# A change to a kernel

A Trainium2 kernel in raw Bass. Each change is traced through the code before it is run; then its result is given, and at the end why.

## The inputs

From the reference program:

~~~python
kernel_name = 'mk_gps_d2_gnn_r32_fb1e00'
~~~

The reference program's inputs, by name, type and shape:

~~~text
x: float32 [625, 512]
src: int32 [10000]
dst: int32 [10000]
L0_gnn_t0: float32 [1]
L0_gnn_mw1_0: float32 [512, 1024]
L0_gnn_mb1_0: float32 [1024]
L0_gnn_mlg_0: float32 [1024]
L0_gnn_mlb_0: float32 [1024]
L0_gnn_mw2_0: float32 [1024, 512]
L0_gnn_mb2_0: float32 [512]
L0_gnn_t1: float32 [1]
L0_gnn_mw1_1: float32 [512, 1024]
L0_gnn_mb1_1: float32 [1024]
L0_gnn_mlg_1: float32 [1024]
L0_gnn_mlb_1: float32 [1024]
L0_gnn_mw2_1: float32 [1024, 512]
L0_gnn_mb2_1: float32 [512]
L0_gnn_t2: float32 [1]
L0_gnn_mw1_2: float32 [512, 1024]
L0_gnn_mb1_2: float32 [1024]
L0_gnn_mlg_2: float32 [1024]
L0_gnn_mlb_2: float32 [1024]
L0_gnn_mw2_2: float32 [1024, 512]
L0_gnn_mb2_2: float32 [512]
L0_gnn_lng_1: float32 [512]
L0_gnn_lnb_1: float32 [512]
L0_gnn_lng_2: float32 [512]
L0_gnn_lnb_2: float32 [512]
L0_gnn_cw: float32 [1536, 512]
L0_gnn_cb: float32 [512]
L0_mix_qkv_w: float32 [512, 1536]
L0_mix_qkv_b: float32 [1536]
L0_mix_ln_g: float32 [512]
L0_mix_ln_b: float32 [512]
L0_mix_out_w: float32 [512, 512]
L0_mix_out_b: float32 [512]
L0_ffn_Wg: float32 [512, 8]
L0_ffn_W1: float32 [8, 512, 64]
L0_ffn_b1: float32 [8, 64]
L0_ffn_W2: float32 [8, 64, 512]
L0_ffn_b2: float32 [8, 512]
L1_gnn_W_e: float32 [8, 512, 64]
L1_gnn_W_r: float32 [8, 512, 64]
L1_gnn_a: float32 [8, 320]
L1_mix_W_qkv: float32 [1536, 512]
L1_mix_b_qkv: float32 [1536]
L1_mix_W_out: float32 [512, 512]
L1_mix_b_out: float32 [512]
L1_ffn_Wg: float32 [512, 8]
L1_ffn_bg: float32 [8]
L1_ffn_W1: float32 [8, 512, 64]
L1_ffn_b1: float32 [8, 64]
L1_ffn_W2: float32 [8, 64, 512]
L1_ffn_b2: float32 [8, 512]
L1_ffn_Ws1: float32 [512, 64]
L1_ffn_bs1: float32 [64]
L1_ffn_Ws2: float32 [64, 512]
L1_ffn_bs2: float32 [512]
~~~

## The kernel

This version passes the check below. Parts that the changes do not touch are left out, as marked.

~~~python
from contextlib import ExitStack
import concourse.bass as bass
from concourse import mybir
F32 = mybir.dt.float32
F16 = mybir.dt.float16
F32R = mybir.dt.float32r
I32 = mybir.dt.int32
U32 = mybir.dt.uint32
ALU = mybir.AluOpType
ACT = mybir.ActivationFunctionType
AX_X = mybir.AxisListType.X
RMAX = bass.bass_isa.ReduceOp.max
N, E, D = 625, 10000, 512
P = 125
NT = N // P
ET = E // P
KC = D // 128
HID = 2 * D
HC = HID // 128
H, HD = 8, 64
LAYERS = 3
ONE_HOTS = 8
GATHERS = 4
TABLE = D + 2 * H
HEADROOM = 64.0
ARENA = 40500
HALF = 2 * ((N + 3) // 4)
PACK = 4096.0
CHUNKS = [(0, 3), (3, 6), (6, 10)]
LAG = 3
NO_EDGE = -1e30
LN_EPS = 1e-5
PI = 3.141592653589793
WX = D + HD + H
WIDE = 96
WP = D + WIDE
HW = 4 * WIDE
ROWS = [("mb1_0", HID), ("mb1_1", HID), ("mb1_2", HID), ("mb2_0", D), ("mb2_1", D), ("mb2_2", D),
# ... lines 39 to 41 left out
COLS = [("mlg_0", HC), ("mlb_0", HC), ("mlg_1", HC), ("mlb_1", HC), ("mlg_2", HC), ("mlb_2", HC),
        ("ln_g", KC), ("ln_b", KC), ("q_b", KC), ("k_b", KC), ("a_prd", KC), ("a_difT", KC)]
def offsets(parts):
    at, out = 0, {}
    for name, n in parts:
        out[name] = (at, n)
        at += n
    return out, at
ROW_AT, ROW_LEN = offsets(ROWS)
COL_AT, COL_LEN = offsets(COLS)
# ... lines 52 to 90 left out
def lagged(*steps):
    out = []
    for i in range(NT + len(steps) - 1):
        for n, step in enumerate(steps):
            if 0 <= i - n < NT:
                out += step(i - n) or []
    return out
class PsumRing:
    SLOTS = 4
    def __init__(self, psum, filled, emptied):
        self.psum, self.filled_sem, self.emptied_sem = psum, filled, emptied
        self.place, self.nth, count = {}, [], {"act": 0, "dve": 0}
        for k, (name, who) in enumerate(psum_jobs()):
            count[who] += 1
            self.place[name] = k
            self.nth.append((who, count[who]))
    def slot(self, name):
        return self.psum[self.place[name] % self.SLOTS]
    def claim(self, pe, name):
        k = self.place[name]
        if k >= self.SLOTS:
            who, n = self.nth[k - self.SLOTS]
            pe.wait_ge(self.emptied_sem[who], n)
        return self.slot(name)
    def filled(self, last_matmul):
        last_matmul.then_inc(self.filled_sem, 1)
    def wait_filled(self, eng, name):
        eng.wait_ge(self.filled_sem, self.place[name] + 1)
        return self.slot(name)
    def emptied(self, last_read, name):
        last_read.then_inc(self.emptied_sem[self.nth[self.place[name]][0]], 1)
    def wait_emptied(self, eng, name):
        who, n = self.nth[self.place[name]]
        eng.wait_ge(self.emptied_sem[who], n)
class Steps:
    def __init__(self, eng, sem):
        self.eng, self.sem, self.n = eng, sem, 0
    def did(self, ins):
        ins.then_inc(self.sem, 1)
        self.n += 1
        return self.n
    def wait(self, n=None):
        self.eng.wait_ge(self.sem, self.n if n is None else n)
def build_gps(nc, a, out):
    with ExitStack() as ctx:
        with nc.sbuf_tensor("arena", [128, ARENA], F32) as arena:
            pass
        rounded = {}
        for at, end, name in ((0, 13824, None), (13824, 18944, "ex_low"), (18944, 29184, None),
                              (29184, 34304, "high_0"), (34304, 39424, "high_1"),
                              (39424, ARENA, None)):
            rounded[name] = ctx.enter_context(
                nc.sbuf_tensor(name or f"beneath_{at}", [128, end - at], F32R))
        def sb(name, shape, dt=F32):
            return ctx.enter_context(nc.sbuf_tensor(name, shape, dt))
        signals = {}
        def sig(name):
            if name not in signals:
                signals[name] = ctx.enter_context(nc.semaphore(name))
            return signals[name]
        ps = ctx.enter_context(nc.psum_tensor("ps", [128, 4096], F32))
        ring = PsumRing([ps[:, 1024 * s:1024 * (s + 1)] for s in range(4)], sig("psum_filled"),
                        {"act": sig("scalar_emptied"), "dve": sig("vector_emptied")})
        table = nc.dram_tensor("table", (N, TABLE), F32, kind="Internal").ap()
        pairs = nc.dram_tensor("pairs", (N * N, H), F32, kind="Internal").ap()
# ... lines 156 to 163 left out
        tcol = sb("tcol", [128, LAYERS])
# ... lines 165 to 167 left out
        xn = sb("xn", [P, NT, D])
        xnT = sb("xnT", [128, KC, N])
        def view(at, *shape, parts=128):
            n = 1
            for s in shape:
                n *= s
            v = arena[0:parts, at:at + n]
            if len(shape) == 2:
                v = v.rearrange("p (a b) -> p a b", a=shape[0])
            if len(shape) == 3:
                v = v.rearrange("p (a b c) -> p a b c", a=shape[0], b=shape[1])
            return v
        def sm(k, *shape, parts=P):
            n = 1
            for s in shape:
                n *= s
            v = small[0:parts, 64 * k:64 * k + n]
            return v.rearrange("p (a b) -> p a b", a=shape[0]) if len(shape) == 2 else v
        def col(name, k, lo=0, hi=128):
            at = COL_AT[name][0] + k
            return cols[lo:hi, at:at + 1]
        def row(name, parts=P, lo=0, n=None):
            at, full = ROW_AT[name]
            n = n or full
            return a["rows"][at + lo:at + lo + n].partition_broadcast(parts)
# ... lines 193 to 200 left out
        ex = view(13824, NT, D, parts=P)
        exm = view(16384, NT, D, parts=P)
# ... lines 203 to 211 left out
        high = [high_0, high_1, high_1]
        ex_low, exm_low = low[:, 0], low[:, 1]
# ... lines 214 to 230 left out
        kv = view(11776, H * (HD + 1) + WIDE - HD - 1)
        qk = view(18944, NT, 2 * D, parts=P)
        kf = qk
        th = view(24064, NT, 2 * D, parts=P)
        qf = view(29184, NT, 2 * D, parts=P)
        q2 = view(34304, NT, D, parts=P)
        va = view(36864, NT * H * (HD + 1) + WIDE - HD - 1, parts=P)
        k3 = xn[:, :, :]
# ... lines 239 to 271 left out
        DT = N * H
        pt = [view(18916 + DT * s, DT, parts=P) for s in range(2)]
        S = view(28916, H, N, parts=P)
# ... lines 275 to 284 left out
        nrm2 = small[0:P, 256:336]
        rn = small[0:P, 336:416]
        tn = small[0:P, 416:496]
        pw = small[0:P, 496:536].rearrange("p (i h) -> p i h", i=NT)
        zt = small[0:P, 536:541]
# ... lines 290 to 292 left out
        minus_half = small[0:P, 960:1024]
# ... lines 294 to 305 left out
        def four_to_bank(k):
            return 512 * (k // 4) + P * (k % 4)
        block = ctx.enter_context(nc.Block())
        @block.sync
        def _(sp):
            def load(dst, src, name):
                sp.dma_start(dst, src).then_inc(sig(name), 16)
            def w(name):
                return a[name].rearrange("(k p) n -> p k n", p=128)
# ... lines 315 to 349 left out
            load(f0w1, w("f0_w1"), "f0_loaded")
            ring.wait_emptied(sp, ("num", LAYERS - 1, KC - 1))
            load(f0b1r, row("f0_b1"), "f0_loaded")
            ring.wait_emptied(sp, ("y", LAYERS - 1, NT - 1))
# ... lines 354 to 383 left out
        def _(pool):
# ... lines 385 to 394 left out
            pool.iota(io8, pattern=[[1, H]], base=0, channel_multiplier=0,
                      allow_small_or_imprecise_dtypes=True).then_inc(sig("ones_ready"), 1)
            st.did(pool.memset(minus_half, -0.5))
            st.wait()
            seen = [0]
            def rsqrt_ln(n=1):
                for _ in range(n):
                    i = seen[0] % NT
                    seen[0] += 1
                    pool.wait_ge(sig("variance_ready"), seen[0])
                    pool.tensor_tensor(rstd[:, i:i + 1], mv[:, i, 1:2], minus_half[:, 0:1],
                                       ALU.pow).then_inc(sig("rstd_ready"), 1)
            def largest_exponent(l):
                pool.wait_ge(sig("zmax_ready"), l + 1)
                pool.partition_all_reduce(zall, zmax, 128, RMAX).then_inc(sig("zall_ready"), 1)
            def leave_exm_low(l):
                for i in range(NT):
                    pool.wait_ge(sig("exm_high"), NT * l + i + 1)
                    pool.tensor_tensor(exm_low[:, i, :], exm[:, i, :],
                                       high[l][:, 1, i, :].bitcast(F32), ALU.subtract)\
                        .then_inc(sig("exm_low_ready"), 1)
            rsqrt_ln(NT)
            largest_exponent(0)
            leave_exm_low(0)
            pool.wait_ge(sig("square_sums"), NT)
            pool.tensor_tensor(rn, nrm2, minus_half[:, 0:1].to_broadcast([P, 80]),
                               ALU.pow).then_inc(sig("rnorm_ready"), 1)
            pool.wait_ge(sig("k_abs"), NT)
            st.did(pool.tensor_tensor(k3, k3, qk[:, :, D:2 * D], ALU.mult))
            st.wait()
            pool.tensor_tensor(k3, k3, qk[:, :, D:2 * D], ALU.mult).then_inc(sig("k_cubed"), 1)
            rsqrt_ln(NT)
            for l in range(LAYERS):
                lagged(lambda i: rsqrt_ln(), lambda i: None, lambda i: rsqrt_ln() if l else None)
                if l + 1 < LAYERS:
                    largest_exponent(l + 1)
                    leave_exm_low(l + 1)
            rsqrt_ln(2 * NT)
            pool.wait_ge(sig("table_stored"), 16 * NT)
            pool.wait_ge(sig("pairs_filled"), 16 * NT)
            def gather(k):
                pool.indirect_dma_start(
                    out=gs[:, k, :], out_offset=None, in_=table,
                    in_offset=bass.IndirectOffsetOnAxis(ap=ix[:, 3 * k:3 * k + 1], axis=0)
                ).then_inc(sig(f"gathered_{k}"), 16)
                pool.indirect_dma_start(
                    out=gd[:, k, :], out_offset=None, in_=table,
                    in_offset=bass.IndirectOffsetOnAxis(ap=ix[:, 3 * k + 1:3 * k + 2], axis=0)
                ).then_inc(sig(f"gathered_{k}"), 16)
            def scatter(k):
                pool.indirect_dma_start(
                    out=pairs, out_offset=bass.IndirectOffsetOnAxis(
                        ap=ix[:, 3 * k + 2:3 * k + 3], axis=0),
                    in_=sc[:, k, :], in_offset=None).then_inc(sig("scattered"), 16)
            for k in range(GATHERS):
                pool.wait_ge(sig("indices_ready"), k + 1)
                gather(k)
            def gather_and_scatter(it, k):
                pool.wait_ge(sig("indices_ready"), it * GATHERS + k + 1)
                pool.sem_inc(sig("gathers_begun"), 1)
                gather(k)
                pool.wait_ge(sig("scores_ready"), it * GATHERS + (k - GATHERS + 1))
                if not (isinstance(it, int) and it == 1 and k == 0):
                    pool.wait_ge(sig("scattered"), it * (16 * GATHERS) + 16 * (k - GATHERS))
                pool.sem_inc(sig("scatters_begun"), 1)
                scatter(k)
# ... lines 461 to 476 left out
        def _(pe):
            mm = pe.matmul
            def turn(name, src_of, widths, at_of=None):
                slot = ring.claim(pe, name)
                for k, n in enumerate(widths):
                    at = at_of(k)
                    src = src_of(k)
                    rows = src.shape[0]
                    last = pe.transpose(slot[0:n, at:at + rows], src, ident[0:rows, 0:rows])
                ring.filled(last)
            def product(slot, m, lhsT_of, rhs_of, ks, n, extra=None):
                for lo in range(0, n, 512):
                    hi = min(lo + 512, n)
                    for k in range(ks):
                        last = mm(slot[0:m, lo:hi], lhsT_of(k), rhs_of(k)[:, lo:hi],
                                  start=(k == 0), stop=(k == ks - 1))
                return last
            def nodes(t, i):
                return lambda k: t[:, k, P * i:P * (i + 1)]
# ... lines 496 to 512 left out
            def turn_xn(n):
                for i in range(NT):
                    pe.wait_ge(sig("xn_ready"), NT * n + i + 1)
                    turn(("xnT", n, i), lambda k: xn[:, i, 128 * k:128 * (k + 1)], [128] * KC,
                         four_to_bank)
# ... lines 518 to 526 left out
            def head_at(h):
                return 512 * (h // 4) + WIDE * (h % 4)
            def mix0():
# ... lines 530 to 540 left out
                def turn_q(i):
                    pe.wait_ge(sig("qf_ready"), i + 1)
                    turn(("qfT", i), lambda k: qf[:, i, 128 * k:128 * (k + 1)], [128] * H,
                         four_to_bank)
                def attend(i):
                    slot = ring.claim(pe, ("mo", i))
                    ring.wait_emptied(pe, ("kv",))
                    ring.wait_emptied(pe, ("qfT", i))
                    for h in range(H):
                        at = head_at(h)
                        last = mm(slot[0:P, at:at + WIDE], qfT[:, i % 2, P * h:P * (h + 1)],
                                  kv[:, (HD + 1) * h:(HD + 1) * h + WIDE], start=True, stop=True,
                                  skip_group_check=True)
                    ring.filled(last)
                def turn_out(i):
                    pe.wait_ge(sig("mo_ready"), i + 1)
                    turn(("moT", i), lambda k: mo[:, i % 2, 128 * k:128 * (k + 1)], [128] * KC,
                         four_to_bank)
                def project(i):
                    slot = ring.claim(pe, ("mw", i))
                    ring.wait_emptied(pe, ("moT", i))
                    ring.filled(product(slot, P, lambda k: moT[:, i % 2, P * k:P * (k + 1)],
                                        lambda k: wo[:, k, :], KC, D))
                lagged(turn_q, attend, turn_out, project)
            for l in range(LAYERS):
                if l == 0:
                    pe.wait_ge(sig("counts_ready"), 1)
                pe.wait_ge(sig("ex_low_ready"), NT * (l + 1))
                pe.wait_ge(sig("exm_low_ready"), NT * (l + 1))
                for j in range(KC):
# ... lines 571 to 586 left out
                def widen(i):
                    slot = ring.claim(pe, ("u", l, i))
                    ring.filled(product(slot, P, nodes(hT, i), lambda k: w1[:, k, :], KC, HID))
                def turn_hidden(i):
                    pe.wait_ge(sig("u_normed"), NT * l + i + 1)
                    turn(("gT", l, i), lambda k: u[:, i % 2, 128 * k:128 * (k + 1)], [128] * HC,
                         four_to_bank)
                def narrow(i):
                    slot = ring.claim(pe, ("y", l, i))
                    if i == 0:
                        pe.wait_ge(sig("w2_loaded"), 16 * (l + 1))
                    ring.wait_emptied(pe, ("gT", l, i))
                    ring.filled(product(slot, P, nodes(gT, i), lambda k: w2[:, k, :], HC, D))
# ... lines 600 to 618 left out
            def turn_f0(i):
                pe.wait_ge(sig("fg_ready"), i + 1)
                turn(("f0T", i), lambda k: fg1[:, i, 128 * k:128 * (k + 1)], [128] * KC,
                     four_to_bank)
            def out_f0(i):
                slot = ring.claim(pe, ("f0o", i))
                ring.wait_emptied(pe, ("f0T", i))
                for k in range(KC):
                    mm(slot[0:P, 0:D], fT[:, i % 2, P * k:P * (k + 1)], f0w2[:, k, :],
                       start=(k == 0), stop=False)
                ring.filled(mm(slot[0:P, 0:D], twos[:, :], f0b2, start=False, stop=True))
# ... lines 630 to 702 left out
            KX = HD + H + 1
            def turn_f1(i):
                pe.wait_ge(sig("g1_ready"), i + 1)
                turn(("f1T", i), lambda k: g1[:, i, 128 * k:min(128 * (k + 1), WX + 1)],
                     [128] * KC + [KX], four_to_bank)
            def out_f1(i):
                slot = ring.claim(pe, ("f1o", i))
                ring.wait_emptied(pe, ("f1T", i))
                for k in range(KC):
                    mm(slot[0:P, 0:D], g1T[:, i % 2, P * k:P * (k + 1)], f1w2[:, k, :],
                       start=(k == 0), stop=False)
                ring.filled(mm(slot[0:P, 0:D], g1T[0:KX, i % 2, 512:512 + P], f1w3,
                               start=False, stop=True))
            lagged(turn_f1, out_f1)
        @block.scalar
        def _(act):
            st = Steps(act, sig("scalar_step"))
            def copy(dst, src):
                return act.activation(dst, src, ACT.Copy)
            def empty_turned(name, dst, n, k=KC):
                slot = ring.wait_filled(act, name)
                ring.emptied(copy(dst, slot[0:128, 0:k * P].rearrange("p (k n) -> p k n", k=k)),
                             name)
            def xn_turned(n):
                for i in range(NT):
                    empty_turned(("xnT", n, i), xnT[:, :, P * i:P * (i + 1)], P)
            def exponentials(l):
                act.wait_ge(sig("zneg_ready"), l + 1)
                for i in range(NT):
                    act.activation(high[l][:, 0, i, :], ex[:, i, :], ACT.Exp,
                                   bias=zneg[0:P, :]).then_inc(sig("ex_high"), 1)
                    act.wait_ge(sig("ex_high"), NT * l + i + 1)
                    act.activation(ex[:, i, :], ex[:, i, :], ACT.Exp, bias=zneg[0:P, :])\
                       .then_inc(sig("ex_ready"), 1)
                for i in range(NT):
                    act.wait_ge(sig("exm_ready"), NT * l + i + 1)
                    act.activation(high[l][:, 1, i, :], exm[:, i, :], ACT.Copy)\
                       .then_inc(sig("exm_high"), 1)
            def copy_counts(n):
                act.wait_ge(sig("one_hots_used"), CHUNKS[n][1] * ONE_HOTS)
                if n:
                    act.wait_ge(sig("unpacked"), n)
                act.activation(raw, ps[0:P, 0:512 * NT].rearrange("p (i n) -> p i n", i=NT)
                               [:, :, 0:HALF], ACT.Copy).then_inc(sig("raw_copied"), 1)
            copy_counts(0)
            exponentials(0)
            copy_counts(1)
            copy_counts(2)
            xn_turned(0)
            for i in range(NT):
                ring.wait_emptied(act, ("qk", i))
                act.activation(th[:, i, :], qk[:, i, :], ACT.Square).then_inc(sig("squares"), 1)
                act.activation(k3[:, i, :], qk[:, i, D:], ACT.Abs).then_inc(sig("k_abs"), 1)
            act.wait_ge(sig("pairs_filled"), 16 * NT)
            act.wait_ge(sig("norms_ready"), 1)
            act.activation(pw, tn.rearrange("p (i s h) -> p i s h", i=NT, s=2)
                           [:, :, 0, :], ACT.Tanh).then_inc(sig("tanh_norm"), 1)
            for i in range(NT):
                act.wait_ge(sig("scaled"), i + 1)
                st.did(act.activation(q2[:, i, :], th[:, i, 0:D], ACT.Square))
            for i in range(NT):
                st.wait(st.n - NT + 1)
                st.did(act.activation(th[:, i, :], th[:, i, :], ACT.Tanh, scale=20.0))
            st.wait()
            act.wait_ge(sig("k_cubed"), 1)
            for f, s, n in ((kf, 1, "k_angles"), (qf, 0, "q_angles")):
                if f is qf:
                    ring.wait_filled(act, ("num", 0, KC - 1))
                for i in range(NT):
                    o = f[:, i, :].rearrange("p (h c e) -> p h c e", h=H, c=2)
                    t = th[:, i, D * s:D * (s + 1)].rearrange("p (h e) -> p h e", h=H)
                    act.activation(o[:, :, 0, :], t, ACT.Sin, scale=PI / 4, bias=PI / 2)\
                       .then_inc(sig(n), 1)
                    act.activation(o[:, :, 1, :], t, ACT.Sin, scale=PI / 4).then_inc(sig(n), 1)
            for i in range(NT):
                act.activation(q2[:, i, :], q2[:, i, :], ACT.Ln, bias=1e-19)\
                   .then_inc(sig("q_logs"), 1)
            for i in range(NT):
                act.wait_ge(sig("q_powers"), i + 1)
                act.activation(q2[:, i, :], q2[:, i, :], ACT.Exp).then_inc(sig("q_feats"), 1)
            def q_turned(i):
                slot = ring.wait_filled(act, ("qfT", i))
                if i == 0:
                    act.wait_ge(sig("q_angles"), 2 * NT)
                if i >= 2:
                    ring.wait_filled(act, ("mo", i - 2))
                o = qfT[:, i % 2, :].rearrange("p (b n) -> p b n", b=2)
                v = slot.rearrange("p (b n) -> p b n", b=2)[:, :, 0:4 * P]
                ring.emptied(copy(o, v), ("qfT", i))
            def mo_turned(i):
                slot = ring.wait_filled(act, ("moT", i))
                if i >= 2:
                    ring.wait_filled(act, ("mw", i - 2))
                for k in range(KC):
                    last = act.activation(moT[:, i % 2, P * k:P * (k + 1)],
                                          slot[:, P * k:P * (k + 1)], ACT.Identity,
                                          scale=col("ln_g", k), bias=col("ln_b", k))
                ring.emptied(last, ("moT", i))
            act.wait_ge(sig("cols_loaded"), 32)
            lagged(q_turned, lambda i: None, mo_turned)
            for l in range(LAYERS):
                for i in range(NT):
                    slot = ring.wait_filled(act, ("gT", l, i))
                    for k in range(HC):
                        at = four_to_bank(k)
                        last = act.activation(gT[:, k, P * i:P * (i + 1)], slot[:, at:at + P],
                                              ACT.Relu, scale=col(f"mlg_{l}", k),
                                              bias=col(f"mlb_{l}", k))
                    ring.emptied(last, ("gT", l, i))
# ... lines 812 to 830 left out
            def edge_turns(lo, hi):
                with act.Fori(lo, hi) as it:
                    for k in range(GATHERS):
                        act.wait_ge(sig("differences"), it * GATHERS + k + 1)
                        act.activation(dif[:, k, :], dif[:, k, :], ACT.Abs)\
                           .then_inc(sig("abs_ready"), 1)
            def kq_turned(*js):
                for j in js:
                    slot = ring.wait_filled(act, ("kT", j))
                    ring.emptied(act.activation(ek[:, j, :], slot[:, 0:N], ACT.Identity,
                                                bias=col("k_b", j)), ("kT", j))
                    slot = ring.wait_filled(act, ("qT", j))
                    ring.emptied(act.activation(qT[:, j, :], slot[:, 0:N], ACT.Identity,
                                                bias=col("q_b", j)), ("qT", j))
            def k_exponentials():
                for j in range(KC):
                    act.wait_ge(sig("kmax_ready"), j + 1)
                    act.activation(ek[:, j, :], ek[:, j, :], ACT.Exp, bias=kmax[:, j:j + 1],
                                   accum_out=ksum[:, j:j + 1]).then_inc(sig("ek_ready"), 1)
            def k_natural():
                ring.wait_emptied(act, ("v1", NT - 1))
                for j in range(KC):
                    slot = ring.wait_filled(act, ("kn", j))
                    ring.emptied(copy(kn[:, :, 128 * j:128 * (j + 1)],
                                      slot[0:P, 0:NT * 128].rearrange("p (i c) -> p i c", i=NT)),
                                 ("kn", j))
            def out_turned():
                for j in range(KC):
                    slot = ring.wait_filled(act, ("oT", j))
                    ring.emptied(copy(oT[:, j, :], slot[:, 0:N]), ("oT", j))
# ... lines 861 to 896 left out
        def _(v):
            st = Steps(v, sig("vector_step"))
            TT, TS, STT = v.tensor_tensor, v.tensor_scalar, v.scalar_tensor_tensor
            lns, lns_done = [0], [0]
            def ln_stats(parts):
                i = lns[0] % NT
                lns[0] += 1
                for n, part in enumerate(parts):
                    st.did(v.bn_stats(stat[:, 12 * i + 6 * n:12 * i + 6 * (n + 1)], part))
                st.wait()
                st.did(v.bn_aggr(mv[:, i, :], stat[:, 12 * i:12 * i + 6 * len(parts)]))
                st.wait()
                TS(mv[:, i, 1:2], mv[:, i, 1:2], LN_EPS, None, ALU.add)\
                    .then_inc(sig("variance_ready"), 1)
            def ln_apply(dst, src):
                i = lns_done[0] % NT
                lns_done[0] += 1
                v.wait_ge(sig("rstd_ready"), lns_done[0])
                return TS(dst, src, mv[:, i, 0:1], rstd[:, i:i + 1], ALU.subtract, ALU.mult)
            def ln_x():
                for i in range(NT):
                    ln_stats([x[:, i, :]])
                for i in range(NT):
                    ln_apply(xn[:, i, :], x[:, i, :]).then_inc(sig("xn_ready"), 1)
            st.did(v.memset(iota16z[:, :], 0.0))
            st.wait()
# ... lines 923 to 934 left out
            st.did(STT(out=dstm, in0=above, scalar=-float(HALF), in1=dstf, op0=ALU.mult,
                       op1=ALU.add))
            st.did(TS(dstw, above, PACK - 1, 1.0, ALU.mult, ALU.add))
            st.wait()
            def one_hots(k, t):
                TS(one_hot[:, k, 0, :], iota16, srcf[:, t], None, ALU.is_equal)\
                    .then_inc(sig("one_hots_ready"), 1)
                TS(one_hot[:, k, 1, 0:HALF], iota16[:, 0:HALF], dstm[:, t], dstw[:, t],
                   ALU.is_equal, ALU.mult)\
                    .then_inc(sig("one_hots_ready"), 1)
# ... lines 945 to 947 left out
            ln_x()
            def one_hot_turns(lo, hi):
                with v.Fori(lo, hi) as it:
                    for k in range(ONE_HOTS):
                        v.wait_ge(sig("one_hots_used"), it * ONE_HOTS + (k + 1 - ONE_HOTS))
                        one_hots(k, bass.ds(it * ONE_HOTS + k, 1))
            def messages(l, i):
                st.did(TS(exm[:, i, :], (xl if l else xn)[:, i, :], 0.0, 1e-7, ALU.max, ALU.add))
                st.wait()
                st.did(TS(ex[:, i, :], exm[:, i, :], tcol[0:P, l:l + 1], None, ALU.mult))
                st.wait()
                st.did(v.reduce_max(zt[:, i:i + 1], ex[:, i, :], AX_X))
            def largest_exponent(l):
                st.wait()
                v.reduce_max(zmax[0:P, :], zt, AX_X).then_inc(sig("zmax_ready"), 1)
                v.wait_ge(sig("zall_ready"), l + 1)
                TS(zneg, zall, -1.0, HEADROOM, ALU.mult, ALU.add).then_inc(sig("zneg_ready"), 1)
            def weigh(l, i):
                v.wait_ge(sig("ex_ready"), NT * l + i + 1)
                TT(exm[:, i, :], exm[:, i, :], ex[:, i, :], ALU.mult).then_inc(sig("exm_ready"), 1)
                v.wait_ge(sig("exm_ready"), NT * l + i + 1)
                TT(ex_low[:, i, :], ex[:, i, :], high[l][:, 0, i, :].bitcast(F32),
                   ALU.subtract).then_inc(sig("ex_low_ready"), 1)
            lower, higher = counts[:, :, 0:HALF], counts[:, :, HALF:]
            def unpack(n):
                v.wait_ge(sig("raw_copied"), n + 1)
                st.did(TS(upper, raw, 1 / PACK, (1 - PACK / 2) / PACK, ALU.mult, ALU.add))
                st.wait()
                st.did(TS(upper, upper, 1.5 * 2 ** 23, -1.5 * 2 ** 23, ALU.add, ALU.add))
                st.wait()
                st.did(STT(out=raw, in0=upper, scalar=-PACK, in1=raw, op0=ALU.mult, op1=ALU.add))
                if n == 0:
                    st.did(v.tensor_copy(higher, upper))
                    st.wait()
                    v.tensor_copy(lower, raw).then_inc(sig("unpacked"), 1)
                    return
                v.wait_ge(sig("unpacked"), n)
                st.did(TT(higher, higher.bitcast(F32), upper, ALU.add))
                st.wait()
                last = TT(lower, lower.bitcast(F32), raw, ALU.add)
                last.then_inc(sig("unpacked" if n + 1 < len(CHUNKS) else "counts_ready"), 1)
            one_hot_turns(1, 3)
            v.wait_ge(sig("cols_loaded"), 32)
            for i in range(NT):
                messages(0, i)
            largest_exponent(0)
            one_hot_turns(3, 4)
            unpack(0)
            one_hot_turns(4, 5)
            for i in range(NT):
                weigh(0, i)
            one_hot_turns(5, 7)
            unpack(1)
            one_hot_turns(7, 10)
            unpack(2)
            def heads(slot, parts=P):
                return slot[0:parts, :].rearrange("p (b n) -> p b n", b=2)[:, :, 0:HW]\
                    .rearrange("p b (h e) -> p b h e", h=4)[:, :, :, 0:HD + 1]
            v.wait_ge(sig("mix0_loaded"), 48)
            v.wait_ge(sig("counts_ready"), 1)
            va4 = va[:, 0:NT * H * (HD + 1)].rearrange("p (i h e) -> p i h e", i=NT, h=H)
            v.memset(va[:, 0:NT * H * (HD + 1)].rearrange("p (g e) -> p g e", e=HD + 1)
                     [:, :, HD:HD + 1], 1.0).then_inc(sig("va_ones"), 1)
            v.memset(va[:, NT * H * (HD + 1):], 0.0).then_inc(sig("va_ones"), 1)
            st.did(v.memset(kv[:, H * (HD + 1):], 0.0))
            def squares(i):
                v.wait_ge(sig("squares"), i + 1)
                v.tensor_reduce(nrm2[:, 16 * i:16 * (i + 1)],
                                th[:, i, :].rearrange("p (g e) -> p g e", e=HD),
                                AX_X, ALU.add).then_inc(sig("square_sums"), 1)
            for i in range(NT):
                slot = ring.wait_filled(v, ("qk", i))
                ring.emptied(TT(qk[:, i, :], slot[0:P, :], qkvr[:, 0:2 * D], ALU.add), ("qk", i))
                slot = ring.wait_filled(v, ("v", i))
                ring.emptied(TT(va4[:, i, :, 0:HD],
                                slot[0:P, 0:D].rearrange("p (h e) -> p h e", h=H),
                                qkvr[:, 2 * D:].rearrange("p (h e) -> p h e", h=H), ALU.add),
                             ("v", i))
                if i >= 1:
                    squares(i - 1)
            squares(NT - 1)
            v.wait_ge(sig("square_sums"), NT)
            v.wait_ge(sig("rnorm_ready"), 1)
            TT(tn, nrm2, rn, ALU.mult).then_inc(sig("norms_ready"), 1)
            for i in range(NT):
                TT(th[:, i, :].rearrange("p (g e) -> p g e", e=HD),
                   qk[:, i, :].rearrange("p (g e) -> p g e", e=HD),
                   rn[:, 16 * i:16 * (i + 1)].unsqueeze(2).to_broadcast([P, 16, HD]),
                   ALU.mult).then_inc(sig("scaled"), 1)
            def aggregate(l, j):
                xT, r = (xlT if l else xnT), rec[j % 2]
                r2 = r.rearrange("p (b n) -> p b n", b=2)
                def halves(slot):
                    return slot.rearrange("p (b n) -> p b n", b=2)[:, :, 0:HALF]
                slot = ring.wait_filled(v, ("den", l, j))
                if KC * l + j >= 2:
                    ring.wait_emptied(v, ("num", *divmod(KC * l + j - 2, KC)))
                st.did(TS(r2, halves(slot), 1e-37, None, ALU.max))
                st.wait()
                ring.emptied(v.reciprocal(r, r), ("den", l, j))
                ring.wait_emptied(v, ("den", l, j))
                slot = ring.wait_filled(v, ("num", l, j))
                ring.emptied(TT(r2, r2, halves(slot), ALU.mult), ("num", l, j))
                ring.wait_emptied(v, ("num", l, j))
                TT(xT[:, j, :], xT[:, j, :], r[:, 0:N], ALU.add).then_inc(sig("hT_ready"), 1)
            aggregate(0, 0)
            v.wait_ge(sig("tanh_norm"), 1)
            st.did(TS(pw, pw, 1.5, 0.75, ALU.mult, ALU.add))
            def feature(f, m, i):
                o = f[:, i, :].rearrange("p (h c e) -> p h c e", h=H, c=2)
                b = m[:, i, :].rearrange("p (h e) -> p h e", h=H).unsqueeze(2)\
                    .to_broadcast([P, H, 2, HD])
                return TT(o, o, b, ALU.mult)
            v.wait_ge(sig("k_cubed"), 1)
            for i in range(NT):
                v.wait_ge(sig("k_angles"), 2 * (i + 1))
                feature(kf, k3, i).then_inc(sig("kf_ready"), 1)
            aggregate(0, 1)
            st.wait()
            for i in range(NT):
                v.wait_ge(sig("q_logs"), i + 1)
                TT(q2[:, i, :].rearrange("p (h e) -> p h e", h=H),
                   q2[:, i, :].rearrange("p (h e) -> p h e", h=H),
                   pw[:, i, :].unsqueeze(2).to_broadcast([P, H, HD]),
                   ALU.mult).then_inc(sig("q_powers"), 1)
            aggregate(0, 2)
            for i in range(NT):
                v.wait_ge(sig("q_feats"), i + 1)
                v.wait_ge(sig("q_angles"), 2 * (i + 1))
                feature(qf, q2, i).then_inc(sig("qf_ready"), 1)
            aggregate(0, 3)
            slot = ring.wait_filled(v, ("kv",))
            ring.emptied(TS(kv[:, 0:H * (HD + 1)].rearrange("p (b h e) -> p b h e", b=2, h=4),
                            heads(slot, 128), 1.0 / N, None, ALU.mult), ("kv",))
            def divide_heads(dst, slot, eps):
                s = heads(slot)
                r = rden[:, 0:H].rearrange("p (b h) -> p b h", b=2)
                st.did(TS(r, s[:, :, :, HD], eps, None, ALU.add))
                st.wait()
                st.did(v.reciprocal(r, r))
                st.wait()
                return TT(dst.rearrange("p (b h e) -> p b h e", b=2, h=4), s[:, :, :, 0:HD],
                          r.unsqueeze(3).to_broadcast([P, 2, 4, HD]), ALU.mult)
            def attended(i):
                slot = ring.wait_filled(v, ("mo", i))
                if i >= 2:
                    ring.wait_filled(v, ("moT", i - 2))
                ring.emptied(divide_heads(mo[:, i % 2, :], slot, 1e-6), ("mo", i))
                ring.wait_emptied(v, ("mo", i))
                ln_stats([mo[:, i % 2, :]])
                ln_apply(mo[:, i % 2, :], mo[:, i % 2, :]).then_inc(sig("mo_ready"), 1)
            def add_to_x(name, i):
                slot = ring.wait_filled(v, name)
                ring.emptied(TT(x[:, i, :], x[:, i, :], slot[0:P, 0:D], ALU.add), name)
            lagged(attended, lambda i: None, lambda i: add_to_x(("mw", i), i))
            v.wait_ge(sig("bias_loaded"), 32)
            ring.wait_emptied(v, ("mw", NT - 1))
            for n in range(2):
                st.did(TT(x[:, :, :], x[:, :, :],
                          biasr[:, D * n:D * (n + 1)].unsqueeze(1).to_broadcast([P, NT, D]),
                          ALU.add))
                st.wait()
            for l in range(LAYERS):
                if l:
                    for j in range(KC):
                        aggregate(l, j)
                v.wait_ge(sig("b1_loaded"), 16 * (l + 1))
                v.wait_ge(sig("b2_loaded"), 16 * (l + 1))
                if l:
                    v.wait_ge(sig("lng_loaded"), 32 * l)
                for i in range(NT + 2):
# ... lines 1119 to 1126 left out
                    if j >= 0:
                        if l and NT * (l - 1) + j:
                            v.wait_ge(sig("xl_ready"), NT * (l - 1) + j)
                        slot = ring.wait_filled(v, ("y", l, j))
                        y = ytmp if l else xl[:, j, :]
                        ring.emptied(TT(y, slot[0:P, 0:D], b2r, ALU.add), ("y", l, j))
                        ring.wait_emptied(v, ("y", l, j))
# ... lines 1134 to 1137 left out
                    if j >= 0:
                        if l:
# ... lines 1140 to 1145 left out
                            STT(out=xl[:, j, :], in0=y, scalar=0.0, in1=xl[:, j, :],
                                op0=ALU.max, op1=ALU.add).then_inc(sig("xl_ready"), 1)
                            v.wait_ge(sig("xl_ready"), NT * (l - 1) + j + 1)
                        if l + 1 < LAYERS:
# ... lines 1150 to 1169 left out
            def two_weights(gap, exp):
                TT(p12[:, 1, :], top8[:, :, 1], top8[:, :, 0], ALU.subtract)\
                    .then_inc(sig(gap), 1)
                v.wait_ge(sig(exp), 1)
                st.did(TS(p12[:, 2, :], p12[:, 0, :], 1.0, None, ALU.add))
                st.wait()
                st.did(v.reciprocal(p12[:, 2, :], p12[:, 2, :]))
                st.wait()
                st.did(TT(p12[:, 0, :], p12[:, 0, :], p12[:, 2, :], ALU.mult))
                st.wait()
# ... lines 1180 to 1199 left out
            for i in range(NT):
# ... lines 1201 to 1217 left out
                v.tensor_reduce(hr[:, i, D + H:D + 2 * H],
                                tmp[:, 0, :].rearrange("p (h e) -> p h e", h=H),
                                AX_X, ALU.add).then_inc(sig("table_ready"), 1)
                v.wait_ge(sig("table_ready"), i + 1)
            ring.wait_emptied(v, ("hrT", NT - 1))
# ... lines 1223 to 1229 left out
            def k_largest(*js):
                for j in js:
                    ring.wait_emptied(v, ("kT", j))
                    v.tensor_reduce(kmax[:, j:j + 1], ek[:, j, :], AX_X, ALU.max, negate=True)\
                        .then_inc(sig("kmax_ready"), 1)
            def values():
                for i in range(NT):
                    slot = ring.wait_filled(v, ("v1", i))
                    ring.emptied(TT(v1[:, i, :], slot[0:P, 0:D], v1r, ALU.add), ("v1", i))
# ... lines 1239 to 1251 left out
            def mix1_out():
                for i in range(NT):
                    slot = ring.wait_filled(v, ("y1", i))
                    st.did(TT(x[:, i, :], x[:, i, :], b1or, ALU.add))
                    st.wait()
                    ring.emptied(TT(x[:, i, :], x[:, i, :], slot[0:P, 0:D], ALU.add), ("y1", i))
            def index(k, t):
                v.tensor_copy(ix[:, 3 * k:3 * k + 1], srci[:, t]).then_inc(sig("gat_step"), 1)
                v.tensor_copy(ix[:, 3 * k + 1:3 * k + 2], dsti[:, t])\
                    .then_inc(sig("indices_ready"), 1)
            def difference(k, landed):
                v.wait_ge(sig(f"gathered_{k}"), landed)
                TT(dif[:, k, :], gs[:, k, 0:D], gd[:, k, 0:D], ALU.subtract)\
                    .then_inc(sig("differences"), 1)
                TT(e8[:, k, :], gs[:, k, D + H:D + 2 * H], gd[:, k, D:D + H], ALU.add)\
                    .then_inc(sig("gat_ends"), 1)
            def score(k, t, number, sent):
# ... lines 1269 to 1274 left out
                v.tensor_reduce(sc[:, k, :], dif[:, k, :].rearrange("p (h e) -> p h e", h=H),
                                AX_X, ALU.add).then_inc(sig("gat_sums"), 1)
                v.tensor_copy(ix[:, 3 * k + 2:3 * k + 3], pairi[:, t])\
                    .then_inc(sig("gat_pairs"), 1)
# ... lines 1279 to 1289 left out
            def edge_tile(it, k):
                def ready():
                    difference(k, (it + 1) * 32)
                    index(k, bass.ds((it + 1) * GATHERS + k, 1))
                if k:
                    ready()
                sent = (it - 1) * (16 * GATHERS) + 16 * k
                score((k - 1) % GATHERS, bass.ds(it * GATHERS + (k - 1), 1), it * GATHERS + k,
                      None if isinstance(it, int) and sent == 0 else sent)
                if not k:
                    ready()
            for k in range(GATHERS):
                edge_tile(1, k)
            def edge_turns(lo, hi):
                with v.Fori(lo, hi) as it:
                    for k in range(GATHERS):
                        edge_tile(it, k)
# ... lines 1307 to 1316 left out
            LAST = ET - GATHERS
# ... lines 1318 to 1321 left out
            for g in range(NT * H + LAG):
                i, h = divmod(g, H)
                if i < NT:
# ... lines 1325 to 1339 left out
                    STT(out=S[:, h, :], in0=S[:, h, :], scalar=0.2, in1=S[:, h, :],
                        op0=ALU.mult, op1=ALU.max).then_inc(sig("leaky_ready"), 1)
                if g >= LAG and (g - LAG) % H == H - 1:
                    j = (g - LAG) // H
# ... lines 1344 to 1362 left out
            for i in range(NT):
# ... lines 1364 to 1373 left out
                STT(out=h3, in0=h3, scalar=0.0, in1=comb.unsqueeze(2).to_broadcast([P, H, HD]),
                    op0=ALU.max, op1=ALU.mult).then_inc(sig("g1_ready"), 1)
            for i in range(NT):
                add_to_x(("f1o", i), i)
def lay_out(i):
    import numpy as np
    heads = i["L1_gnn_a"].reshape(H, 5, HD).transpose(1, 0, 2).reshape(5, H * HD)
# ... lines 1381 to 1392 left out
    def experts(w):
        return w.transpose(1, 0, 2).reshape(D, H * HD)
    def zeros(rows, columns):
        return np.zeros((rows, columns), np.float32)
# ... lines 1397 to 1413 left out
def kernel(**inputs):
    import numpy as np
    import concourse.bacc as bacc
    from concourse.bass_utils import run_bass_kernel_spmd
    nc = bacc.Bacc("TRN2", target_bir_lowering=False, num_devices=1)
    laid = lay_out({n: np.asarray(v) for n, v in inputs.items()})
    arrays = {f"in_{n}": v for n, v in laid.items()}
    aps = {n: nc.dram_tensor(f"in_{n}", v.shape, mybir.dt.from_np(v.dtype),
                             kind="ExternalInput").ap() for n, v in laid.items()}
    out = nc.dram_tensor("out", (N, D), F32, kind="ExternalOutput").ap()
    build_gps(nc, aps, out)
    return run_bass_kernel_spmd(nc, [arrays], core_ids=[0]).results[0]["out"]
~~~

## The check

Each version is built for the chip and then run in the instruction-level simulator with its race detector on. The run must end, and the outputs must be finite and agree with the reference within bounds. A version can fail by a data race, a semaphore race, a deadlock, NaN or inf, wrong values, a read of memory that it has not written, or a refusal by the build. The simulator fills memory that was never written with NaN and refuses most reads of bytes that still belong to an earlier tile.

## Change 1, to the kernel above

~~~diff
--- before.py
+++ after.py
@@ -414,15 +414,34 @@
                                        high[l][:, 1, i, :].bitcast(F32), ALU.subtract)\
                         .then_inc(sig("exm_low_ready"), 1)
             rsqrt_ln(NT)
+            pool.wait_ge(sig("cols_loaded"), 32)
+            for i in range(NT):
+                pool.wait_ge(sig("xn_ready"), i + 1)
+                st.did(pool.tensor_scalar(exm[:, i, :], xn[:, i, :], 0.0, 1e-7, ALU.max, ALU.add))
+                st.wait()
+                pool.tensor_scalar(ex[:, i, :], exm[:, i, :], tcol[0:P, 0:1], None, ALU.mult)\
+                    .then_inc(sig("messages_ready"), 1)
             largest_exponent(0)
+            for i in range(NT):
+                pool.wait_ge(sig("ex_ready"), i + 1)
+                pool.tensor_tensor(exm[:, i, :], exm[:, i, :], ex[:, i, :], ALU.mult)\
+                    .then_inc(sig("exm_ready"), 1)
+                pool.wait_ge(sig("exm_ready"), i + 1)
+                pool.tensor_tensor(ex_low[:, i, :], ex[:, i, :], high[0][:, 0, i, :].bitcast(F32),
+                                   ALU.subtract).then_inc(sig("ex_low_ready"), 1)
             leave_exm_low(0)
-            pool.wait_ge(sig("square_sums"), NT)
-            pool.tensor_tensor(rn, nrm2, minus_half[:, 0:1].to_broadcast([P, 80]),
-                               ALU.pow).then_inc(sig("rnorm_ready"), 1)
-            pool.wait_ge(sig("k_abs"), NT)
-            st.did(pool.tensor_tensor(k3, k3, qk[:, :, D:2 * D], ALU.mult))
-            st.wait()
-            pool.tensor_tensor(k3, k3, qk[:, :, D:2 * D], ALU.mult).then_inc(sig("k_cubed"), 1)
+            def norms():
+                pool.wait_ge(sig("square_sums"), NT)
+                pool.tensor_tensor(rn, nrm2, minus_half[:, 0:1].to_broadcast([P, 80]),
+                                   ALU.pow).then_inc(sig("rnorm_ready"), 1)
+            for i in range(NT):
+                if i == NT - 1:
+                    norms()
+                pool.wait_ge(sig("k_abs"), i + 1)
+                st.did(pool.tensor_tensor(k3[:, i, :], k3[:, i, :], qk[:, i, D:], ALU.mult))
+                st.wait()
+                pool.tensor_tensor(k3[:, i, :], k3[:, i, :], qk[:, i, D:], ALU.mult)\
+                    .then_inc(sig("k_cubed"), 1)
             rsqrt_ln(NT)
             for l in range(LAYERS):
                 lagged(lambda i: rsqrt_ln(), lambda i: None, lambda i: rsqrt_ln() if l else None)
@@ -753,27 +772,35 @@
                 ring.wait_emptied(act, ("qk", i))
                 act.activation(th[:, i, :], qk[:, i, :], ACT.Square).then_inc(sig("squares"), 1)
                 act.activation(k3[:, i, :], qk[:, i, D:], ACT.Abs).then_inc(sig("k_abs"), 1)
-            act.wait_ge(sig("pairs_filled"), 16 * NT)
             act.wait_ge(sig("norms_ready"), 1)
             act.activation(pw, tn.rearrange("p (i s h) -> p i s h", i=NT, s=2)
                            [:, :, 0, :], ACT.Tanh).then_inc(sig("tanh_norm"), 1)
-            for i in range(NT):
-                act.wait_ge(sig("scaled"), i + 1)
-                st.did(act.activation(q2[:, i, :], th[:, i, 0:D], ACT.Square))
-            for i in range(NT):
-                st.wait(st.n - NT + 1)
-                st.did(act.activation(th[:, i, :], th[:, i, :], ACT.Tanh, scale=20.0))
-            st.wait()
-            act.wait_ge(sig("k_cubed"), 1)
-            for f, s, n in ((kf, 1, "k_angles"), (qf, 0, "q_angles")):
-                if f is qf:
-                    ring.wait_filled(act, ("num", 0, KC - 1))
-                for i in range(NT):
+            def halves_tanh(s):
+                for i in range(NT):
+                    act.wait_ge(sig("scaled_k" if s else "scaled_q"), i + 1)
+                    t = th[:, i, D * s:D * (s + 1)]
+                    if not s:
+                        st.wait(st.n - 0)
+                    act.activation(t, t, ACT.Tanh, scale=20.0).then_inc(sig("tanh_done"), 1)
+            def angles(f, s, name):
+                for i in range(NT):
+                    act.wait_ge(sig("tanh_done"), NT * (1 - s) + i + 1)
                     o = f[:, i, :].rearrange("p (h c e) -> p h c e", h=H, c=2)
                     t = th[:, i, D * s:D * (s + 1)].rearrange("p (h e) -> p h e", h=H)
                     act.activation(o[:, :, 0, :], t, ACT.Sin, scale=PI / 4, bias=PI / 2)\
-                       .then_inc(sig(n), 1)
-                    act.activation(o[:, :, 1, :], t, ACT.Sin, scale=PI / 4).then_inc(sig(n), 1)
+                       .then_inc(sig(name), 1)
+                    act.activation(o[:, :, 1, :], t, ACT.Sin, scale=PI / 4)\
+                       .then_inc(sig(name), 1)
+            halves_tanh(1)
+            act.wait_ge(sig("k_cubed"), NT)
+            angles(kf, 1, "k_angles")
+            act.wait_ge(sig("pairs_filled"), 16 * NT)
+            for i in range(NT):
+                act.wait_ge(sig("scaled_q"), i + 1)
+                st.did(act.activation(q2[:, i, :], th[:, i, 0:D], ACT.Square))
+            halves_tanh(0)
+            ring.wait_filled(act, ("num", 0, KC - 1))
+            angles(qf, 0, "q_angles")
             for i in range(NT):
                 act.activation(q2[:, i, :], q2[:, i, :], ACT.Ln, bias=1e-19)\
                    .then_inc(sig("q_logs"), 1)
@@ -986,17 +1013,13 @@
                 st.wait()
                 last = TT(lower, lower.bitcast(F32), raw, ALU.add)
                 last.then_inc(sig("unpacked" if n + 1 < len(CHUNKS) else "counts_ready"), 1)
-            one_hot_turns(1, 3)
-            v.wait_ge(sig("cols_loaded"), 32)
-            for i in range(NT):
-                messages(0, i)
+            one_hot_turns(1, 4)
+            unpack(0)
+            for i in range(NT):
+                v.wait_ge(sig("messages_ready"), i + 1)
+                st.did(v.reduce_max(zt[:, i:i + 1], ex[:, i, :], AX_X))
             largest_exponent(0)
-            one_hot_turns(3, 4)
-            unpack(0)
-            one_hot_turns(4, 5)
-            for i in range(NT):
-                weigh(0, i)
-            one_hot_turns(5, 7)
+            one_hot_turns(4, 7)
             unpack(1)
             one_hot_turns(7, 10)
             unpack(2)
@@ -1029,11 +1052,12 @@
             v.wait_ge(sig("square_sums"), NT)
             v.wait_ge(sig("rnorm_ready"), 1)
             TT(tn, nrm2, rn, ALU.mult).then_inc(sig("norms_ready"), 1)
-            for i in range(NT):
-                TT(th[:, i, :].rearrange("p (g e) -> p g e", e=HD),
-                   qk[:, i, :].rearrange("p (g e) -> p g e", e=HD),
-                   rn[:, 16 * i:16 * (i + 1)].unsqueeze(2).to_broadcast([P, 16, HD]),
-                   ALU.mult).then_inc(sig("scaled"), 1)
+            for s, name in ((1, "scaled_k"), (0, "scaled_q")):
+                for i in range(NT):
+                    TT(th[:, i, D * s:D * (s + 1)].rearrange("p (g e) -> p g e", e=HD),
+                       qk[:, i, D * s:D * (s + 1)].rearrange("p (g e) -> p g e", e=HD),
+                       rn[:, 16 * i + H * s:16 * i + H * (s + 1)].unsqueeze(2)
+                       .to_broadcast([P, H, HD]), ALU.mult).then_inc(sig(name), 1)
             def aggregate(l, j):
                 xT, r = (xlT if l else xnT), rec[j % 2]
                 r2 = r.rearrange("p (b n) -> p b n", b=2)
@@ -1051,6 +1075,7 @@
                 ring.wait_emptied(v, ("num", l, j))
                 TT(xT[:, j, :], xT[:, j, :], r[:, 0:N], ALU.add).then_inc(sig("hT_ready"), 1)
             aggregate(0, 0)
+            aggregate(0, 1)
             v.wait_ge(sig("tanh_norm"), 1)
             st.did(TS(pw, pw, 1.5, 0.75, ALU.mult, ALU.add))
             def feature(f, m, i):
@@ -1058,11 +1083,15 @@
                 b = m[:, i, :].rearrange("p (h e) -> p h e", h=H).unsqueeze(2)\
                     .to_broadcast([P, H, 2, HD])
                 return TT(o, o, b, ALU.mult)
-            v.wait_ge(sig("k_cubed"), 1)
+            v.wait_ge(sig("k_cubed"), NT)
             for i in range(NT):
                 v.wait_ge(sig("k_angles"), 2 * (i + 1))
                 feature(kf, k3, i).then_inc(sig("kf_ready"), 1)
-            aggregate(0, 1)
+            aggregate(0, 2)
+            aggregate(0, 3)
+            slot = ring.wait_filled(v, ("kv",))
+            ring.emptied(TS(kv[:, 0:H * (HD + 1)].rearrange("p (b h e) -> p b h e", b=2, h=4),
+                            heads(slot, 128), 1.0 / N, None, ALU.mult), ("kv",))
             st.wait()
             for i in range(NT):
                 v.wait_ge(sig("q_logs"), i + 1)
@@ -1070,15 +1099,10 @@
                    q2[:, i, :].rearrange("p (h e) -> p h e", h=H),
                    pw[:, i, :].unsqueeze(2).to_broadcast([P, H, HD]),
                    ALU.mult).then_inc(sig("q_powers"), 1)
-            aggregate(0, 2)
             for i in range(NT):
                 v.wait_ge(sig("q_feats"), i + 1)
                 v.wait_ge(sig("q_angles"), 2 * (i + 1))
                 feature(qf, q2, i).then_inc(sig("qf_ready"), 1)
-            aggregate(0, 3)
-            slot = ring.wait_filled(v, ("kv",))
-            ring.emptied(TS(kv[:, 0:H * (HD + 1)].rearrange("p (b h e) -> p b h e", b=2, h=4),
-                            heads(slot, 128), 1.0 / N, None, ALU.mult), ("kv",))
             def divide_heads(dst, slot, eps):
                 s = heads(slot)
                 r = rden[:, 0:H].rearrange("p (b h) -> p b h", b=2)
~~~

### Trace

**Step 1. Hunks in order.**
- Pool, part a: after `rsqrt_ln(NT)`, Pool waits `cols_loaded`, builds `exm` and `ex` for layer 0 from `xn`, and increments the new `messages_ready`.
- Pool, part b: after `largest_exponent(0)` Pool does the layer 0 weighing (`exm_ready`, `ex_low_ready`).
- Pool, part c: the cube of `k3` is split per i, `k_cubed` now ends at NT = 5, and `norms()` runs before the last one.
- Scalar: `scaled` becomes `scaled_k` and `scaled_q`. Tanh runs in halves with the new `tanh_done`. The K angles come before the Q work, and the `pairs_filled` wait moves later.
- Vector, counting phase: `messages(0, i)`, `weigh(0, i)` and the `cols_loaded` wait are removed; the one-hot turns are regrouped and only `reduce_max` into `zt` remains.
- Vector, mix phase: `th` is scaled K half first, then Q half; `aggregate(0, ·)` and the `kv` evacuation move earlier; `k_cubed` is waited to NT.

**Step 2. Pool messages.** Does Pool read written data? `pool.wait_ge(sig("xn_ready"), i + 1)` covers `xn[:, i, :]`, and `cols_loaded` at 32 covers `tcol`. The second instruction reads `exm` after `st.wait()`. `reduce_max` on Vector waits `messages_ready` i + 1. All operands are in SBUF, so the Trainium skill's ban on GpSimd touching PSUM is not met. Vector's later `messages(l, i)` reads `tcol` without its own `cols_loaded` wait, but the `messages_ready` wait carries Pool's wait over to Vector. Closed.

**Step 3. Exponentials and weighing.** Scalar overwrites `ex` after `zneg_ready` 1. That follows `zall_ready`, `zmax_ready` and Vector's `st.wait()` over all five `reduce_max` reads. Pool's product waits `ex_ready` i + 1, which Scalar issues after waiting `ex_high`, so `high_0` is written too. `ex_low` occupies 13824..16384, the same bytes as `ex`. Pool waits `exm_ready` i + 1 before overwriting them, so the product's read is done. Scalar's copy of `exm` waits `exm_ready`, and `leave_exm_low` waits `exm_high`. `exm_ready` and `ex_low_ready` get Pool's five increments in layer 0 and Vector's only from layer 1 on, behind waits that depend on the first five. Closed.

**Step 4. Is there a cycle in the counting phase?** `one_hot_turns(1, 4)` waits at most `one_hots_used` 24 (it = 3, k = 7: 24 + 8 - 8). `copy_counts(0)` needs exactly 24 and stands first on Scalar. `unpack(0)` waits `raw_copied` 1. After `largest_exponent(0)`, `one_hot_turns(4, 7)` waits at most 48 (it = 6), and chunk 1 ends at 6 × 8 = 48. Meanwhile Scalar's `exponentials(0)` needs Pool's `exm_ready`, which needs only `ex_ready`. Then `copy_counts(1)` needs 48 and `unpacked` 1. The last turns reach 72 of 80. No cycle appears.

**Step 5. Cube and norms on Pool.** Trip i = 0 waits `k_abs` 1, multiplies `k3[:, 0, :]` by `qk[:, 0, D:]`, waits its step, and multiplies again. Trip 4 first runs `norms()`, which needs `square_sums` 5. Vector gives that from `squares`, which do not depend on `k_cubed`. Overwriting `xn` through `k3` is ordered after Pool's message reads, because Vector passes `messages_ready` before it empties `qk`, and Scalar waits for that. Scalar and Vector both wait `k_cubed` 5. Closed.

**Step 6. `th` in halves.** Vector writes K halves i = 0..4 (columns 512..1023), then Q halves (0..511), all after `square_sums` 5. `halves_tanh(1)` waits `scaled_k` i + 1 and increments `tanh_done` to 5. `angles(kf, 1, ...)` waits 1..5. Later the Q squares wait `scaled_q`, and `halves_tanh(0)` waits all Scalar steps before overwriting the Q half. `angles(qf, 0, ...)` waits 6..10. For `th` itself the order holds.

**Step 7. What does `angles(kf, ...)` overwrite?** `kf = qk`, and `qk = view(18944, NT, 2 * D, parts=P)`. The view `o` is `f[:, i, :]` split as h = 8, c = 2, e = 64. The two Sin writes therefore fill all 1024 columns of `qk[:, i, :]`: for h = 0, columns 0..63 and 64..127, up to h = 7. Columns 0..511 are the Q projection. Vector still reads that in the second pass, `qk[:, i, D * s:D * (s + 1)]` with s = 0, which increments `scaled_q`.

Does any wait put the read before the write? Scalar's waits before the first Sin of trip 0 are `norms_ready` 1, `scaled_k` 1..5, `k_cubed` 5 and `tanh_done` 1.
- `norms_ready` precedes both scaling passes.
- `scaled_k` 5 is Vector's fifth K product, issued before the first Q product.
- `k_cubed` comes from Pool, whose only waits on other engines in the cube loop are `k_abs` and `square_sums`.
- `tanh_done` is Scalar's own.

`act.wait_ge(sig("scaled_q"), i + 1)` stands only after the whole `angles(kf, 1, "k_angles")` call. The old code waited `scaled` 1..5, each covering both halves of one i, before any angle; that cover left with the removed block.

**Step 8. Trips by hand.** i = 0: Scalar writes `qk[:, 0, 0:1024]` while Vector may be at any of its five Q products, the one reading `qk[:, 0, 0:512]` included. i = 2 and i = 4 stand the same way: trip 4 writes `qk[:, 4, ...]` after `tanh_done` 5, with `scaled_q` possibly below 5. The engines run independently, as the Trainium skill's architecture page states, synchronising only through semaphores; a likely head start for Vector is not an order. The write and read are on the same bytes with no edge between them.

**Step 9. Remaining places.** `feature(kf, k3, i)` waits `k_angles` 2(i + 1). Aggregates 0 to 3 come before `kv`, and `kv` needs `kf_ready`, issued earlier on Vector. `angles(qf)` waits the last `num`, which needs no Q result, so no cycle shows. The q-power step keeps its `st.wait()` for `pw`. The start of the mix0 body, the PSUM job order and most of sync's loads are left out, so any wait there is not judged.

**Step 10. Forecast.** The other moved accesses have closing lines. The Q-half read of `qk` against the K-angle write through `kf` has none and lacks an edge on every schedule, so the race detector should report it first, ahead of any value error from a late Q product.

Verdict before the run: it fails with a data race (chance of passing: 4 in 100).

### Result

The version failed with a data race.

~~~text
RaceCondition: Single-core race (core 0)
WRITE(arena) without proper synchronization with prior op READ(arena) which is DVE instruction #237, but this WRITE is only synchronized with DVE instructions through #236.
Prior Instruction I-5176 : DVE TensorTensor out=[dt.float32@arena_set+24064:[[40500, 125], [1, 512]]] in=[dt.float32@arena_set+18944:[[40500, 125], [1, 512]], dt.float32@small_set+336:[[1024, 125], [1, 8], [0, 64]]] op=AluOpType.mult  update:S[scaled_q]++1
Current Instruction I-3642 : ACT Activation wait:S[tanh_done]>=1 out=[dt.float32@arena_set+18944:[[40500, 125], [128, 8], [1, 64]]] in=[dt.float32@arena_set+24576:[[40500, 125], [1, 512]], 1.5707963267948966, 0.7853981633974483, 0] func=ActivationFunctionType.Sin  update:S[k_angles]++1
~~~

## Trying a fix

Step 7 found it: ACT's Sin through `kf` (I-3642, after `tanh_done` 1) overwrites half of the columns 0 to 511 at 18944 that DVE's `scaled_q` product I-5176 reads. Each K-angle trip needs `scaled_q` i + 1, because it overwrites only row i.

~~~diff
--- before.py
+++ after.py
@@ -786,4 +786,6 @@
                 for i in range(NT):
                     act.wait_ge(sig("tanh_done"), NT * (1 - s) + i + 1)
+                    if s:
+                        act.wait_ge(sig("scaled_q"), i + 1)
                     o = f[:, i, :].rearrange("p (h c e) -> p h c e", h=H, c=2)
                     t = th[:, i, D * s:D * (s + 1)].rearrange("p (h e) -> p h e", h=H)
~~~

Count i + 1 of `scaled_q` can only come from Vector's first i + 1 Q products, so row i has been read before either Sin writes it. Vector issues those products straight after the K products without waiting for Scalar, so no cycle arises. The remaining risk is a second fault behind the first, likely in left-out code that depends on the moved waits or on the old `scaled` semaphore. Chance of passing: 80 in 100.

The patched version passed the check.

The run confirms that the named race is gone and no second fault shows; the patched version was not run on a chip. The patch cures the fault: trip i waits for the first i + 1 Q products and for no later one. It gives up only the overlap of that trip's Sin writes with those products. The later `scaled_q` waits before the Q squares are now already met and could go.

## Why change 1 failed

The rule comes from the Trainium skill's architecture page: engines run in parallel and are ordered only by semaphores. Before the change, `act.wait_ge(sig("scaled"), i + 1)` for all five i preceded every angle, and each product covered both halves. A chip is exposed to the unpatched race too: a late Q product would read sines. How often that would happen was not run.

The trace in hindsight. Steps 7 and 8 decided the case and hold. Recounted: the one-hot waits reach 24, 48 and 72, and `tanh_done` runs 1..5 and then 6..10.

Step 3's placing of `ex_low`, and its remark that Vector's increments begin in layer 1, rest on left-out lines, as do step 2's cover of `tcol` by `cols_loaded` at 32 and step 9's `kf_ready` edge in mix0. The patched version leaves the accesses of steps 2 to 5 unchanged and passes, so the check raises nothing against them.

To carry over. When one pass over a buffer is split into two with separate semaphores, and another engine later overwrites the whole buffer through an alias, check that the overwrite is ordered, by its own wait or through another one, after the reads of both passes, not only of the one whose result it consumes.
